# A change to a kernel

A Trainium2 kernel in Tile for eight cores. Each change is traced through the code before it is run; then its result is given, and at the end why.

## The inputs

From the reference program:

~~~python
kernel_name = 'mk_macaron_d1_jaxref_r8_b28879'
_drawn_inputs = setup_float32
def setup_float32(seed: int=0):
    np.random.seed(seed)
    _w = jnp.asarray
    def _L0_attn_setup():
        import jax, jax.numpy as jnp
        import numpy as np
        D_MODEL = 256
        D_HEAD = 128
        N_HEADS = 16
        D_LATENT = 64
        B = 2
        S = 256
        key = jax.random.key(0)
        ks = jax.random.split(key, 6)
        sc = 0.02
        return {'x': jax.random.normal(ks[0], (B, S, D_MODEL), jnp.float32), 'W_down': jax.random.normal(ks[1], (D_LATENT, D_MODEL), jnp.float32) * sc, 'W_uk': jax.random.normal(ks[2], (N_HEADS * D_HEAD, D_LATENT), jnp.float32) * sc, 'W_uv': jax.random.normal(ks[3], (N_HEADS * D_HEAD, D_LATENT), jnp.float32) * sc, 'W_q': jax.random.normal(ks[4], (N_HEADS * D_HEAD, D_MODEL), jnp.float32) * sc, 'W_o': jax.random.normal(ks[5], (D_MODEL, N_HEADS * D_HEAD), jnp.float32) * sc}
    _L0_attn_in = _L0_attn_setup()
    def _L0_ffn_setup():
        import jax, jax.numpy as jnp
        import numpy as np
        import math
        NUM_EXPERTS = 12
        TOP_K = 2
        CAP_FACTOR = 1.25
        key = jax.random.key(0)
        k0, k1, k2, k3, k4 = jax.random.split(key, 5)
        B, S, H, F = (4, 512, 256, 32)
        hidden_states = jax.random.normal(k0, (B, S, H), jnp.float32)
        gate_w = jax.random.normal(k1, (NUM_EXPERTS, H), jnp.float32) * 0.02
        w1 = jax.random.normal(k2, (NUM_EXPERTS, F, H), jnp.float32) * 0.02
        w2 = jax.random.normal(k3, (NUM_EXPERTS, H, F), jnp.float32) * 0.02
        w3 = jax.random.normal(k4, (NUM_EXPERTS, F, H), jnp.float32) * 0.02
        return dict(hidden_states=hidden_states, gate_w=gate_w, w1=w1, w2=w2, w3=w3)
    _L0_ffn_in = _L0_ffn_setup()
    _d = {'L0_attn_x': _L0_attn_in['x'], 'L0_attn_W_down': _L0_attn_in['W_down'], 'L0_attn_W_uk': _L0_attn_in['W_uk'], 'L0_attn_W_uv': _L0_attn_in['W_uv'], 'L0_attn_W_q': _L0_attn_in['W_q'], 'L0_attn_W_o': _L0_attn_in['W_o'], 'L0_ffn_gate_w': _L0_ffn_in['gate_w'], 'L0_ffn_w1': _L0_ffn_in['w1'], 'L0_ffn_w2': _L0_ffn_in['w2'], 'L0_ffn_w3': _L0_ffn_in['w3']}
    _x0 = _d['L0_attn_x']
    _d['L0_attn_x'] = jax.random.normal(jax.random.fold_in(jax.random.key(0), 1), (2, 512, 256), dtype=_x0.dtype)
    del _x0
    return _d
def setup_float32(seed=0):
    import zlib
    import numpy as np
    out = dict(_drawn_inputs(seed))
    spreads = {}
    factors = {'L0_attn_W_down': 7.206,
     'L0_attn_W_uk': 8.0,
     'L0_attn_W_uv': 6.324,
     'L0_attn_W_q': 8.0,
     'L0_attn_W_o': 6.436,
     'L0_ffn_gate_w': 8.0,
     'L0_ffn_w1': 8.0,
     'L0_ffn_w2': 8.0,
     'L0_ffn_w3': 8.0}
    for name, (base, spread) in spreads.items():
        noise = np.random.default_rng([zlib.crc32(name.encode()), seed]).standard_normal(out[name].shape)
        drawn = base * np.exp(spread * noise) if base else spread * noise
        out[name] = jnp.asarray(drawn.astype(out[name].dtype))
    for name, factor in factors.items():
        out[name] = (out[name] * factor).astype(out[name].dtype)
    return out
def setup_inputs():
    return {k: jnp.asarray(v).astype(jnp.bfloat16) for k, v in setup_float32(0).items()}
~~~

## The kernel

This version passes the check below. Lines that stand in the diff are not repeated here, as marked.

~~~python
from concourse import mybir
import concourse.bass as bass
F32 = mybir.dt.float32
F16 = mybir.dt.float16
BF = mybir.dt.bfloat16
U32 = mybir.dt.uint32
ALU = mybir.AluOpType
ACT = mybir.ActivationFunctionType
AX = mybir.AxisListType
MESH = ("core_a", "core_b", "hbm")
NEG = -1.0e30
CAP = 107.0
SHIFT = 16.0
GROUPS = [[0, 1, 2], [3, 4, 5], [6, 7]]
def input_shard_spec():
    return {
        "L0_attn_x": ("core_a", None, None),
        "L0_attn_W_q": (MESH, None),
        "L0_attn_W_uk": (MESH, None),
        "L0_attn_W_uv": (MESH, None),
        "L0_attn_W_o": (None, MESH),
    }
def kernel(tc, ins, outs):
    nc = tc.nc
    out = outs[0]
    V, S, G, T, SP = nc.vector, nc.scalar, nc.gpsimd, nc.tensor, nc.sync
    with tc.sbuf_pool(name="sb", bufs=1) as sb, tc.psum_pool(name="ps", bufs=1) as ps, tc.manual_schedule():
        def big(name):
            return ps.tile([128, 2, 512], F32, name=name, tag="big", bufs=2)
        def small(shape, dt, name):
            return ps.tile(shape, dt, name=name, tag="small", bufs=4)
# ... lines 32 to 46 stand in the diff
            out=w1n[:],
            in_=ins["L0_ffn_w1"][:, :, :].rearrange("e f d -> (e f) d").rearrange("(c p) d -> p c d", p=128),
        )
        SP.dma_start(
            out=w3n[:],
            in_=ins["L0_ffn_w3"][:, :, :].rearrange("e f d -> (e f) d").rearrange("(c p) d -> p c d", p=128),
# ... lines 53 to 59 stand in the diff
        SP.dma_start(out=wq[:], in_=ins["L0_attn_W_q"][:, :].rearrange("(h p) d -> p h d", p=128))
        wuk = st([128, 2, 64], BF, "wuk")
        SP.dma_start(out=wuk[:], in_=ins["L0_attn_W_uk"][:, :].rearrange("(h p) l -> p h l", p=128))
        won = st([128, 2, 256], BF, "won")
        SP.dma_start(out=won[:], in_=ins["L0_attn_W_o"][:, :].rearrange("(c p) d -> p c d", p=128))
        wuv = st([128, 2, 64], BF, "wuv")
        SP.dma_start(out=wuv[:], in_=ins["L0_attn_W_uv"][:, :].rearrange("(h p) l -> p h l", p=128))
        def ones_tile(shape, name, dt=BF, val=1.0, eng=V):
            t = st(shape, dt, name)
            eng.memset(t[:], val)
            return t
        def asel(t, pattern, op, fill, base, cm):
            G.affine_select(out=t, in_=t, pattern=pattern, compare_op=op, fill=fill, base=base, channel_multiplier=cm)
        idb = ones_tile([128, 128], "idb", val=0.0)
        tri = ones_tile([128, 128], "tri")
        ones128 = ones_tile([128, 128], "ones128")
        asel(idb[:], [[-1, 128]], ALU.not_equal, 1.0, 0, 1)
        one1 = ones_tile([128, 1], "one1", F32)
        pid_v = V.partition_id()
        j_v = pid_v % 4
        b4_v = nc.s_assert_within(pid_v - j_v, 0, 4, skip_runtime_bounds_check_because="pid is below 8")
        junk = st([128, 1], F32, "junk")
        S.activation(out=junk[:], in_=one1[:], func=ACT.Silu)
        colk = st([32, 32], F32, "colk")
        keyrow = st([1, 32], F32, "keyrow")
        for t in (keyrow, colk):
            G.iota(t[:], pattern=[[16, 2], [1, 4], [4, 4]], base=0, channel_multiplier=0, allow_small_or_imprecise_dtypes=True)
        iot = st([128, 2, 12], F32, "iot")
        G.iota(iot[:], pattern=[[0, 2], [1, 12]], base=0, channel_multiplier=0, allow_small_or_imprecise_dtypes=True)
        asel(tri[:], [[1, 128]], ALU.is_gt, 0.0, 0, -1)
        asel(tri[:], [[-32, 4], [0, 32]], ALU.is_ge, 0.0, 0, 1)
        selx = st([128, 32], BF, "selx")
        V.tensor_copy(out=selx[:], in_=idb[:, bass.ds(j_v * 32, 32)])
        epst = ones_tile([128, 3, 9], "epst", F32, 0.0)
        V.memset(epst[:, :, 8:9], 256e-5)
        nhalf = ones_tile([128, 1], "nhalf", F32, -0.5)
        mms = [ones_tile([128, 36], "mm%d" % i, val=0.0) for i in range(2)]
        idh = st([128, 128], F16, "idh")
        V.tensor_copy(out=idh[:], in_=idb[:])
        sel = st([24, 384], F16, "sel")
        V.tensor_tensor(
            out=sel[:].rearrange("s (e f) -> s e f", f=32),
            in0=idb[0:24, 0:12].unsqueeze(2).to_broadcast([24, 12, 32]),
            in1=idb[0:24, 12:24].unsqueeze(2).to_broadcast([24, 12, 32]),
            op=ALU.add,
        )
        sgn = ones_tile([128, 2], "sgn", F32, 0.25)
        V.memset(sgn[:, 1:2], -0.25)
        half2 = ones_tile([128, 2], "half2", F32, 0.25)
        with tc.collective(
            replica_groups=[list(range(8))],
            shared_outs=[A_all[:], M_all[:], lat_all[:], cnt1_all[:], cnt3_all[:]] + [t[:] for t in y_alls],
            sems=9,
        ) as cc:
            sA, sM, sL, s1, s3 = cc.sems[:5]
            sY = cc.sems[5:]
            def gather(dst, src, sem, pat, sizes=None):
                inc = cc.remote_dma_broadcast_einops(dst, src, remote_sem=sem, repeat=pat, sizes=sizes)
                cc.wait_inc(sem, inc, acquire=[dst])
            def fill(n, w=128):
                f = big("fill")
                for i in range(n):
# ... lines 122 to 129 stand in the diff
                G.tensor_tensor(out=rstd[:], in0=mv[:, 1:2], in1=nhalf[:], op=ALU.pow)
                return mv, rstd
            def normalize(xin, mv, rstd, name):
                xn = st([128, 256], F16, name + "xn")
                V.tensor_scalar(out=xn[:], in0=xin, scalar1=mv[:, 0:1], scalar2=rstd[:], op0=ALU.subtract, op1=ALU.mult)
                return xn
            def transposed(xn, name):
                xnT = st([128, 2, 128], F16, name + "xnT")
                tp = small([128, 2, 128], F16, name + "tp")
                for c in range(2):
# ... lines 140 to 155 stand in the diff
                V.tensor_sub(out=d[:], in0=top[:, 0:1], in1=top[:, 1:2])
                return m, d
            def count(mm, n):
                cps = small([4, 36], F32, n + "cps")
                T.matmul(cps[:], lhsT=blk[:], rhs=mm[:], start=True, stop=True)
                return cps
            def send_counts(cps, cnt_all, sem, n):
                cmy = st([4, 36], BF, n + "cmy")
                V.tensor_copy(out=cmy[:], in_=cps[:])
                gather(cnt_all[:], cmy[:], sem, "R q f -> S (R q) f")
            def weigh(m, d, rstd, n):
                hr = st([128, 1], F32, n + "hr")
                V.tensor_scalar(out=hr[:], in0=rstd[:], scalar1=0.5, scalar2=None, op0=ALU.mult)
                th = st([128, 1], F32, n + "th")
                S.activation(out=th[:], in_=d[:], func=ACT.Tanh, scale=hr[:])
                rw = st([128, 2], F32, n + "rw")
                V.scalar_tensor_tensor(out=rw[:], in0=sgn[:], scalar=th[:], in1=half2[:], op0=ALU.mult, op1=ALU.add)
                mrw = st([128, 2, 12], F16, n + "mrw")
                V.tensor_tensor(out=mrw[:], in0=m, in1=rw[:].unsqueeze(2).to_broadcast([128, 2, 12]), op=ALU.mult)
                return mrw
            def weights_T(mrw, n):
                mps = small([24, 128], F16, n + "mps")
                transp(mps[:], mrw[:].rearrange("p k e -> p (k e)"), idh[:])
                mT = st([24, 128], F16, n + "mT")
                S.copy(out=mT[:], in_=mps[:])
                return mT
            def kept(cnt_all, mm, mT, n):
                pos = small([24, 128], F32, n + "pos")
                T.matmul(pos[:], lhsT=mm[:, 12:36], rhs=tri[:], start=True, stop=False)
                T.matmul(pos[:], lhsT=cnt_all[:, 12:36], rhs=pre[:].rearrange("q k i -> q (k i)"), start=False, stop=False)
                T.matmul(pos[:], lhsT=cnt_all[:, 0:24], rhs=ones128[0:32, :], start=False, stop=True)
                cT = st([24, 128], F16, n + "cT")
                V.scalar_tensor_tensor(out=cT[:], in0=pos[:], scalar=CAP, in1=mT[:], op0=ALU.is_lt, op1=ALU.mult)
                return cT
            def hidden_mm(xnT, n, k):
                hp = small([128, 2, 128], F32, n + "hp")
                for m in range(2):
                    for c in range(2):
                        T.matmul(hp[:, m, :], lhsT=w13T[:, m, c, k * 128 : k * 128 + 128], rhs=xnT[:, c, :], start=(c == 0), stop=(c == 1))
                return hp
            def hidden_p(hp, n, k):
                h1 = st([128, 128], F32, n + "h1_%d" % k)
                S.copy(out=h1[:], in_=hp[:, 0, :])
                p = st([128, 128], F32, n + "p_%d" % k)
                V.tensor_tensor(out=p[:], in0=hp[:, 1, :], in1=h1[:], op=ALU.mult)
                return p
            def hidden_u(p, n, k):
                u = st([128, 128], F16, n + "u_%d" % k)
                S.activation(out=u[:], in_=p[:], func=ACT.Silu)
                return u
            def combine(us, cT, yp, n):
                ces = []
                for k in range(3):
# ... lines 209 to 223 stand in the diff
                for k in range(4):
                    T.matmul(
                        xtp[:, c, 32 * k : 32 * k + 32],
                        lhsT=xb[:, k, c * 128 : c * 128 + 128],
                        rhs=selx[:],
                        start=True,
# ... lines 230 to 250 stand in the diff
                wps = wpsb[:, m, 0:384].bitcast(BF).rearrange("p (c f) -> p c f", c=2)
                for c in range(2):
                    for k in range(3):
# ... lines 254 to 305 stand in the diff
                for h in range(2):
                    T.matmul(Aps[:, c, h, :], lhsT=wq[:, h, c * 128 : c * 128 + 128], rhs=wuk[:, h, :], start=True, stop=True)
            S.activation(out=A_my[:], in_=Aps[:], func=ACT.Copy, scale=128.0**-0.5)
            gather(A_all[:], A_my[:].rearrange("p c h l -> p (c h l)"), sA, "R p f -> S p R f")
            wdT = st([128, 2, 128], BF, "wdT")
# ... lines 311 to 346 stand in the diff
                T.matmul(lps[:], lhsT=wdT[:, c, :], rhs=xnT2[:, c, :], start=(c == 0), stop=(c == 1))
            lat_my = st([128, 128], F16, "lat_my")
            V.tensor_copy(out=lat_my[:], in_=lps[:])
            gather(lat_all[:], lat_my[:], sL, "R p f -> S p R f")
            qT = st([128, 8, 128], F16, "qT")
            for g in range(2):
                qps = small([128, 4, 128], F32, "qps")
                for r in range(4):
                    for c in range(2):
                        T.matmul(
                            qps[:, r, :],
                            lhsT=A_all[:, g * 4 + r, c * 128 : c * 128 + 128],
                            rhs=xnT2[:, c, :],
                            start=(c == 0),
                            stop=(c == 1),
# ... lines 362 to 390 stand in the diff
            scores(*steps[0])
            scores(*steps[1])
            lvp = small([128, 4, 64], F16, "lvp")
            for k in range(4):
                transp(lvp[:, k, :], lat[0:64, k].rearrange("p j i -> p (j i)"), idh[0:64, 0:64])
            V.tensor_copy(out=latv[:, :, 0:64], in_=lvp[:])
            def project(g):
                pairs = GROUPS[g]
                tpc = small([128, len(pairs), 128], F16, "tpc")
                for r in range(len(pairs)):
                    transp(tpc[:, r, :], cns[g][:, 2 * r : 2 * r + 2, :].rearrange("p h l -> p (h l)"), idh[:])
# ... lines 402 to 467 stand in the diff
                gather(y_alls[k][:], y[32 * k : 32 * k + 32, :], sY[k], "R (h s) f -> S (R h) s f", dict(h=4, s=8))
        outv = out[:, :, :].rearrange("b (k m s) d -> k b m (s d)", k=4, s=8)
        for k in range(4):
            (SP, S, G, SP)[k].dma_start(
                out=outv[k], in_=y_alls[k][:].rearrange("p s d -> p (s d)")
            )
~~~

## The check

Each version is built for the chip and then run in the instruction-level simulator with its race detector on. The run must end, and the outputs must be finite and agree with the reference within bounds. A version can fail by a data race, a semaphore race, a deadlock, NaN or inf, wrong values, a read of memory that it has not written, or a refusal by the build. The simulator fills memory that was never written with NaN and refuses most reads of bytes that still belong to an earlier tile. Tile gives a tile its slot at its first write; tiles of one tag take their slots in the order in which the code first writes them, while other ready work may be reordered; a deadlock over slots is found when the kernel is built.

## Change 1, to the kernel above

~~~diff
--- before.py
+++ after.py
@@ -32,15 +32,15 @@
         def st(shape, dt, name):
             return sb.tile(shape, dt, name=name)
         A_all = st([128, 8, 256], F16, "A_all")
-        M_all = st([128, 8, 256], F16, "M_all")
+        M_all = st([128, 8, 268], F16, "M_all")
         lat_all = st([128, 8, 128], F16, "lat_all")
         cnt1_all = st([32, 36], BF, "cnt1_all")
         cnt3_all = st([32, 36], BF, "cnt3_all")
         y_alls = [st([32, 8, 256], BF, "y_all%d" % k) for k in range(4)]
         xb = st([128, 4, 256], BF, "xb")
-        SP.dma_start(out=xb[:], in_=ins["L0_attn_x"][0, :, :].rearrange("(k p) d -> p k d", p=128))
+        S.dma_start(out=xb[:], in_=ins["L0_attn_x"][0, :, :].rearrange("(k p) d -> p k d", p=128))
         gw = st([12, 256], BF, "gw")
-        S.dma_start(out=gw[:], in_=ins["L0_ffn_gate_w"][:, :])
+        SP.dma_start(out=gw[:], in_=ins["L0_ffn_gate_w"][:, :])
         w1n = st([128, 3, 256], BF, "w1n")
         w3n = st([128, 3, 256], BF, "w3n")
         S.dma_start(
@@ -53,7 +53,7 @@
         )
         w2n = st([128, 2, 12, 32], BF, "w2n")
         for t in range(2):
-            SP.dma_start(out=w2n[:, t], in_=ins["L0_ffn_w2"][:, :, :].rearrange("e (p t) f -> t p e f", t=2)[t])
+            SP.dma_start(out=w2n[:, t], in_=ins["L0_ffn_w2"][:, :, :].rearrange("e (t p) f -> t p e f", t=2)[t])
         wdn = st([64, 256], BF, "wdn")
         SP.dma_start(out=wdn[:], in_=ins["L0_attn_W_down"][:, :])
         wq = st([128, 2, 256], BF, "wq")
@@ -122,8 +122,9 @@
                     T.matmul(f[:, 0, 0:w], lhsT=ones128[:], rhs=ones128[:, 0:w], start=True, stop=True)
             def transp(dst_ps, src, ident):
                 T.transpose(dst_ps, src, ident)
-            def stats(xin, i, name):
+            def stats_a(xin, i):
                 V.bn_stats(out=epst[:, i, 0:6], in_=xin)
+            def stats_b(i, name):
                 mv = st([128, 2], F32, name + "mv")
                 V.bn_aggr(out=mv[:], in_=epst[:, i, :])
                 rstd = st([128, 1], F32, name + "rstd")
@@ -140,16 +141,13 @@
                     transp(tp[:, c, :], xn[:, c * 128 : c * 128 + 128], idh[:])
                 V.tensor_copy(out=xnT[:], in_=tp[:])
                 return xnT
-            def top2(xT_, gT_, mv, mm, n):
-                lgp = small([128, 12], F32, n + "lgp")
-                for c in range(2):
-                    T.matmul(lgp[:], lhsT=xT_[:, c, :], rhs=gT_[:, c, :], start=(c == 0), stop=(c == 1))
-                lg = st([128, 12], F32, n + "lg")
-                V.scalar_tensor_tensor(out=lg[:], in0=nGs[:], scalar=mv[:, 0:1], in1=lgp[:], op0=ALU.mult, op1=ALU.add)
+            def top2(lg, mm, n, between=lambda i: None):
                 top = st([128, 8], F32, n + "top")
-                V.max(out=top[:], in_=lg[:])
+                V.max(out=top[:], in_=lg)
+                between(0)
                 idx = st([128, 8], U32, n + "idx")
-                V.max_index(out=idx[:], in_max=top[:], in_values=lg[:])
+                V.max_index(out=idx[:], in_max=top[:], in_values=lg)
+                between(1)
                 m = mm[:, 12:36].rearrange("p (k e) -> p k e", k=2)
                 V.tensor_tensor(out=m, in0=iot[:], in1=idx[:, 0:2].unsqueeze(2).to_broadcast([128, 2, 12]), op=ALU.is_equal)
                 d = st([128, 1], F32, n + "d")
@@ -209,15 +207,40 @@
                     ce = small([128, 128], F32, n + "ce")
                     T.matmul(ce[:], lhsT=sel[:, k * 128 : k * 128 + 128], rhs=cT[:], start=True, stop=True)
                     ces.append(ce)
-                for k in range(3):
-                    hs = st([128, 128], F16, n + "hs_%d" % k)
+                hss = [st([128, 128], F16, n + "hs_%d" % k) for k in range(3)]
+                for k, hs in enumerate(hss):
                     V.tensor_tensor(out=hs[:], in0=ces[k][:], in1=us[k][:], op=ALU.mult)
-                    T.matmul(yp[:], lhsT=hs[:], rhs=w2T[:, k, :], start=False, stop=(k == 2), skip_group_check=True)
+                    T.matmul(yp, lhsT=hs[:], rhs=w2T[:, k, :], start=False, stop=(k == 2), skip_group_check=True)
+                return hss
             blkf = st([128, 4], F32, "blkf")
             V.tensor_reduce(out=blkf[:], in_=idb[:].rearrange("p (q i) -> p q i", i=32), axis=AX.X, op=ALU.add)
             blk = st([128, 4], BF, "blk")
             V.tensor_copy(out=blk[:], in_=blkf[:])
-            fill(18)
+            fill(14)
+            gT = st([128, 2, 12], BF, "gT")
+            gps = small([128, 2, 16], BF, "gps")
+            for c in range(2):
+                transp(gps[:, c, 0:12], gw[:, c * 128 : c * 128 + 128], idb[0:12, 0:12])
+            V.tensor_copy(out=gT[:], in_=gps[:, :, 0:12])
+            Gs_ps = small([128, 12], F32, "Gs_ps")
+            for c in range(2):
+                T.matmul(Gs_ps[:], lhsT=ones128[:], rhs=gT[:, c, :], start=(c == 0), stop=(c == 1))
+            fill(5)
+            gcf = st([128, 2, 12], F32, "gcf")
+            V.scalar_tensor_tensor(
+                out=gcf[:],
+                in0=Gs_ps[:].unsqueeze(1).to_broadcast([128, 2, 12]),
+                scalar=-1.0 / 256.0,
+                in1=gT[:],
+                op0=ALU.mult,
+                op1=ALU.add,
+            )
+            gc = st([128, 2, 2, 12], BF, "gc")
+            V.tensor_copy(out=gc[:, 0], in_=gcf[:])
+            V.tensor_tensor(out=gc[:, 1], in0=gcf[:], in1=gc[:, 0], op=ALU.subtract)
+            def gated(ps_, lhs, start=True, stop=True):
+                for i, (c, q) in enumerate([(0, 0), (1, 0), (0, 1), (1, 1)]):
+                    T.matmul(ps_, lhsT=lhs(c), rhs=gc[:, q, c, :], start=start and i == 0, stop=stop and i == 3, skip_group_check=True)
             xT = st([128, 2, 128], BF, "xT")
             xtp = small([128, 2, 128], F32, "xtp")
             for c in range(2):
@@ -230,21 +253,12 @@
                         stop=True,
                     )
             S.copy(out=xT[:], in_=xtp[:])
-            gT = st([128, 2, 12], BF, "gT")
-            gps = small([128, 2, 16], BF, "gps")
-            for c in range(2):
-                transp(gps[:, c, 0:12], gw[:, c * 128 : c * 128 + 128], idb[0:12, 0:12])
-            V.tensor_copy(out=gT[:], in_=gps[:, :, 0:12])
             x0 = big("x0")[:, 0, 0:256]
             for k in range(4):
                 T.matmul(x0[32 * k : 32 * k + 32, :], lhsT=selx[:], rhs=xb[:, k, :], start=True, stop=True, tile_position=(0, 32 * k))
-            mv1, rstd1 = stats(x0, 0, "l1")
-            Gs_ps = small([128, 12], F32, "Gs_ps")
-            for c in range(2):
-                T.matmul(Gs_ps[:], lhsT=ones128[:], rhs=gT[:, c, :], start=(c == 0), stop=(c == 1))
-            nGs = st([128, 12], F32, "nGs")
-            S.activation(out=nGs[:], in_=Gs_ps[:], func=ACT.Copy, scale=-1.0)
-            m1, d1 = top2(xT, gT, mv1, mms[0], "r1")
+            lgp1 = small([128, 12], F32, "lgp1")
+            gated(lgp1[:], lambda c: xT[:, c, :])
+            stats_a(x0, 0)
             w13T = st([128, 2, 2, 384], BF, "w13T")
             wpsb = big("wps")
             def w13(m, wn):
@@ -254,52 +268,51 @@
                         transp(wps[:, c, k * 128 : k * 128 + 128], wn[:, k, c * 128 : c * 128 + 128], idb[:])
                 S.copy(out=w13T[:, m], in_=wps)
             w13(1, w3n)
+            ln1 = []
+            m1, d1 = top2(lgp1[:], mms[0], "r1", lambda i: ln1.extend(stats_b(0, "l1")) if i == 0 else None)
+            mv1, rstd1 = ln1
+            w13(0, w1n)
+            idf = st([128, 128], F32, "idf")
+            V.tensor_copy(out=idf[:], in_=idb[:])
+            cps1 = count(mms[0], "r1")
             xn1 = normalize(x0, mv1, rstd1, "l1")
-            cps1 = count(mms[0], "r1")
             send_counts(cps1, cnt1_all, s1, "r1")
+            fill(3)
+            xnT1 = transposed(xn1, "l1")
             mrw1 = weigh(m1, d1, rstd1, "r1")
+            w2T = st([128, 3, 256], BF, "w2T")
+            w2ps = big("w2ps")[:, 0, 0:384].bitcast(BF).rearrange("p (c h) -> p c h", c=3)
+            for c in range(3):
+                for t in range(2):
+                    transp(w2ps[:, c, t * 128 : t * 128 + 128], w2n[:, t, 4 * c : 4 * c + 4, :].rearrange("p e f -> p (e f)"), idb[:])
+            S.copy(out=w2T[:, 0], in_=w2ps[:, 0])
+            hps = [hidden_mm(xnT1, "f1", k) for k in range(3)]
             key_ps = small([32, 1], F32, "key_ps")
             T.matmul(key_ps[:], lhsT=keyrow[:], rhs=one1[0:1, :], start=True, stop=True)
             key = st([32, 1], F32, "key")
             V.tensor_copy(out=key[:], in_=key_ps[:])
             pre8 = st([32, 32], BF, "pre8")
             V.tensor_scalar(out=pre8[:], in0=colk[:], scalar1=key[:], scalar2=None, op0=ALU.is_gt)
+            ps1 = [hidden_p(hps[0], "f1", 0)]
             pre = st([32, 4, 32], BF, "pre")
             V.tensor_copy(out=pre[:], in_=pre8[:, bass.ds(pid_v * 4, 4)].unsqueeze(2).to_broadcast([32, 4, 32]))
+            V.tensor_copy(out=w2T[:, 1], in_=w2ps[:, 1])
+            ps1.append(hidden_p(hps[1], "f1", 1))
+            us1 = [hidden_u(ps1[0], "f1", 0)]
+            mT1 = weights_T(mrw1, "r1")
+            ps1.append(hidden_p(hps[2], "f1", 2))
+            V.tensor_copy(out=w2T[:, 2], in_=w2ps[:, 2])
+            us1 += [hidden_u(ps1[k], "f1", k) for k in (1, 2)]
             Ps = []
             for g, pairs in enumerate(GROUPS):
                 Ps.append([st([128, len(pairs), 2, 128], BF, "P_%d_%d" % (g, k)) for k in range(4)])
                 for k in range(1, 4):
                     G.memset(Ps[g][k][:, :, :, 0 : 32 * k], 0.0)
-            mr = ones_tile([128, 32], "mr", val=NEG)
-            for h in (0, 64):
-                asel(mr[h : h + 64, :], [[-1, 32]], ALU.is_gt, 0.0, 0, 1)
-            w13(0, w1n)
-            xnT1 = transposed(xn1, "l1")
-            mT1 = weights_T(mrw1, "r1")
-            hps = [hidden_mm(xnT1, "f1", k) for k in range(3)]
-            w2T = st([128, 3, 256], BF, "w2T")
-            w2ps = big("w2ps")[:, 0, 0:384].bitcast(BF).rearrange("p (c t h) -> p c t h", c=3, t=2)
-            for c in range(3):
-                for t in range(2):
-                    transp(w2ps[:, c, t, :], w2n[:, t, 4 * c : 4 * c + 4, :].rearrange("p e f -> p (e f)"), idb[:])
-            wm = ones_tile([128, 224], "wm", val=0.0)
-            nshift = ones_tile([128, 1], "nshift", F32, -SHIFT)
-            for h in (0, 64):
-                V.tensor_copy(out=wm[h : h + 32, 96:128], in_=idb[h : h + 32, h : h + 32])
-                V.memset(wm[h + 32 : h + 33, 128:224], 1.0)
-            ml = st([128, 128], BF, "ml")
-            off = nc.s_assert_within(96 - j_v * 32, 0, 96, skip_runtime_bounds_check_because="j is below 4")
-            V.tensor_copy(out=ml[:], in_=wm[:, bass.ds(off, 128)])
-            idf = st([128, 128], F32, "idf")
-            V.tensor_copy(out=idf[:], in_=idb[:])
-            gTf = st([128, 2, 12], F32, "gTf")
-            V.tensor_copy(out=gTf[:], in_=gT[:])
-            latv = st([128, 4, 65], BF, "latv")
-            V.memset(latv[:, :, 64:65], 1.0)
-            ps1 = [hidden_p(hps[k], "f1", k) for k in range(3)]
-            V.tensor_copy(out=w2T[:].rearrange("p c (h t) -> p c t h", t=2), in_=w2ps)
-            us1 = [hidden_u(ps1[k], "f1", k) for k in range(3)]
+            w2g_ps = small([128, 3, 12], F32, "w2g_ps")
+            for k in range(3):
+                gated(w2g_ps[:, k], lambda c: w2n[:, c, 4 * k : 4 * k + 4, :].rearrange("p e f -> p (e f)"))
+            w2g = st([128, 3, 12], F16, "w2g")
+            V.tensor_copy(out=w2g[:], in_=w2g_ps[:])
             A_my = st([128, 2, 2, 64], F16, "A_my")
             Aps = small([128, 2, 2, 64], F32, "Aps")
             for c in range(2):
@@ -311,36 +324,45 @@
             wdps = small([128, 2, 64], BF, "wdps")
             for c in range(2):
                 transp(wdps[:, c, :], wdn[:, c * 128 : c * 128 + 128], idb[0:64, 0:64])
-            yp1 = small([128, 256], F32, "yp1")
+            yp1 = big("yp1")[:, 0, 0:256]
             for k in range(4):
                 T.matmul(yp1[32 * k : 32 * k + 32, :], lhsT=selx[:], rhs=xb[:, k, :], start=True, stop=False, tile_position=(0, 32 * k), skip_group_check=True)
             cT1 = kept(cnt1_all, mms[0], mT1, "r1")
-            combine(us1, cT1, yp1, "c1")
-            mv2, rstd2 = stats(yp1[:], 1, "l2")
-            x1 = st([128, 256], F32, "x1")
-            S.copy(out=x1[:], in_=yp1[:])
-            for hh in range(2):
-                V.tensor_copy(out=wdT[:, :, hh * 64 : hh * 64 + 64], in_=wdps[:])
             woT = st([128, 2, 256], BF, "woT")
             wops = small([128, 2, 256], BF, "wops")
             for h in range(2):
                 for c in range(2):
                     transp(wops[:, h, c * 128 : c * 128 + 128], won[:, c, h * 128 : h * 128 + 128], idb[:])
-            V.tensor_copy(out=woT[:], in_=wops[:])
-            M_my = st([128, 256], F16, "M_my")
-            Mps = small([128, 256], F32, "Mps")
+            S.copy(out=woT[:], in_=wops[:])
+            hss1 = combine(us1, cT1, yp1, "c1")
+            stats_a(yp1, 1)
+            mv2, rstd2 = stats_b(1, "l2")
+            x1 = st([128, 256], F32, "x1")
+            S.copy(out=x1[:], in_=yp1)
+            for hh in range(2):
+                V.tensor_copy(out=wdT[:, :, hh * 64 : hh * 64 + 64], in_=wdps[:])
+            Gw_ps = small([128, 2, 12], F32, "Gw_ps")
             for h in range(2):
-                T.matmul(Mps[h * 64 : h * 64 + 64, :], lhsT=wuv[:, h, :], rhs=woT[:, h, :], start=True, stop=True)
+                gated(Gw_ps[:, h], lambda c: won[:, c, h * 128 : h * 128 + 128])
+            Gw = st([128, 2, 12], F16, "Gw")
+            V.tensor_copy(out=Gw[:], in_=Gw_ps[:])
+            M_my = st([128, 268], F16, "M_my")
+            Mps = small([128, 268], F32, "Mps")
+            for h in range(2):
+                T.matmul(Mps[h * 64 : h * 64 + 64, 0:256], lhsT=wuv[:, h, :], rhs=woT[:, h, :], start=True, stop=True)
+            aps2 = small([128, 268], F32, "aps")
+            aps, lg3 = aps2[:, 0:256], aps2[:, 256:268]
+            T.matmul(aps, lhsT=idf[:], rhs=x1[:], start=True, stop=False, skip_group_check=True)
+            for h in range(2):
+                T.matmul(Mps[h * 64 : h * 64 + 64, 256:268], lhsT=wuv[:, h, :], rhs=Gw[:, h, :], start=True, stop=True)
             S.copy(out=M_my[:], in_=Mps[:])
             gather(M_all[:], M_my[:], sM, "R p f -> S p R f")
             S.activation(out=junk[:], in_=x1[:, 0:1], func=ACT.Exp)
-            xn2 = normalize(yp1[:], mv2, rstd2, "l2")
-            aps2 = small([128, 2, 256], F32, "aps")
-            aps, apsT = aps2[:, 0], aps2[:, 1].rearrange("p (c t) -> p c t", c=2)
-            T.matmul(aps, lhsT=idf[:], rhs=x1[:], start=True, stop=False, skip_group_check=True)
-            for c in range(2):
-                T.matmul(apsT[:, c], lhsT=x1[:, c * 128 : c * 128 + 128], rhs=idf[:], start=False, stop=False, skip_group_check=True)
-            fill(4)
+            gated(lg3, lambda c: xT[:, c, :], start=False, stop=False)
+            for k in range(3):
+                T.matmul(lg3, lhsT=hss1[k][:], rhs=w2g[:, k, :], start=False, stop=False, skip_group_check=True)
+            xn2 = normalize(yp1, mv2, rstd2, "l2")
+            fill(5)
             xnT2 = transposed(xn2, "l2")
             lps = small([128, 128], F32, "lps")
             for c in range(2):
@@ -362,29 +384,46 @@
                         )
                 S.copy(out=qT[:, 4 * g : 4 * g + 4, :], in_=qps[:])
             fill(10)
+            wm = ones_tile([128, 224], "wm", val=0.0)
+            nshift = ones_tile([128, 1], "nshift", F32, -SHIFT)
+            for h in (0, 64):
+                V.tensor_copy(out=wm[h : h + 32, 96:128], in_=idb[h : h + 32, h : h + 32])
+                V.memset(wm[h + 32 : h + 33, 128:224], 1.0)
+            ml = st([128, 128], BF, "ml")
+            off = nc.s_assert_within(96 - j_v * 32, 0, 96, skip_runtime_bounds_check_because="j is below 4")
+            V.tensor_copy(out=ml[:], in_=wm[:, bass.ds(off, 128)])
+            latv = st([128, 4, 65], BF, "latv")
+            V.memset(latv[:, :, 64:65], 1.0)
+            mr = ones_tile([128, 32], "mr", val=NEG)
+            for h in (0, 64):
+                asel(mr[h : h + 64, :], [[-1, 32]], ALU.is_gt, 0.0, 0, 1)
             lat = st([128, 4, 4, 32], F16, "lat")
             V.tensor_copy(
                 out=lat[:].rearrange("p k j i -> p j k i"),
                 in_=lat_all[:, bass.ds(b4_v, 4), :].rearrange("p j (k i) -> p j k i", i=32),
             )
-            steps = [(g, k) for g in range(len(GROUPS)) for k in range(4)]
+            steps = [(g, ks) for g in range(len(GROUPS)) for ks in ((0,), (1,), (2, 3))]
             scs = {}
-            def scores(g, k):
-                pairs, n = GROUPS[g], 128 - 32 * k
-                sc = big("sc")
-                lk = lat[:, k].rearrange("p j i -> p (j i)")
-                for h in range(2):
-                    hp = slice(64 * h, 64 * h + 64)
-                    scv = sc[:, h, 0 : len(pairs) * n].rearrange("p (r t) -> p r t", t=n)
-                    T.matmul(scv, lhsT=lk[hp], rhs=qT[hp, pairs[0] : pairs[-1] + 1, 32 * k : 128], start=True, stop=False)
-                    T.matmul(
-                        scv[:, :, 0:32],
-                        lhsT=ml[hp, :],
-                        rhs=mr[hp, :].unsqueeze(1).to_broadcast([64, len(pairs), 32]),
-                        start=False,
-                        stop=True,
-                    )
-                scs[g, k] = sc
+            def scores(g, ks):
+                pairs, sc, at = GROUPS[g], big("sc"), 0
+                for k in ks:
+                    n = 128 - 32 * k
+                    lk = lat[:, k].rearrange("p j i -> p (j i)")
+                    scv = sc[:, :, at : at + len(pairs) * n].rearrange("p h (r t) -> p h r t", t=n)
+                    at += len(pairs) * n
+                    for h in range(2):
+                        hp = slice(64 * h, 64 * h + 64)
+                        T.matmul(scv[:, h], lhsT=lk[hp], rhs=qT[hp, pairs[0] : pairs[-1] + 1, 32 * k : 128], start=True, stop=False)
+                    for h in range(2):
+                        hp = slice(64 * h, 64 * h + 64)
+                        T.matmul(
+                            scv[:, h, :, 0:32],
+                            lhsT=ml[hp, :],
+                            rhs=mr[hp, :].unsqueeze(1).to_broadcast([64, len(pairs), 32]),
+                            start=False,
+                            stop=True,
+                        )
+                    scs[g, k] = scv
             ctxT = st([128, 8, 128], F16, "ctxT")
             ctx = {}
             cns = {}
@@ -402,68 +441,69 @@
                 V.tensor_copy(out=ctxT[:, pairs[0] : pairs[-1] + 1, :], in_=tpc[:])
                 def out_proj():
                     for r in pairs:
-                        for c in range(2):
-                            T.matmul(apsT[:, c], lhsT=M_all[:, r, c * 128 : c * 128 + 128], rhs=ctxT[:, r, :], start=False, stop=(r == 7), skip_group_check=True)
+                        T.matmul(lg3, lhsT=ctxT[:, r, :], rhs=M_all[:, r, 256:268], start=False, stop=(r == 7), skip_group_check=True)
                     for r in pairs:
-                        T.matmul(aps, lhsT=ctxT[:, r, :], rhs=M_all[:, r, :], start=False, stop=(r == 7), skip_group_check=True)
+                        T.matmul(aps, lhsT=ctxT[:, r, :], rhs=M_all[:, r, 0:256], start=False, stop=(r == 7), skip_group_check=True)
                 return out_proj
-            Pts = {}
-            for t, (g, k) in enumerate(steps):
-                pairs, n = GROUPS[g], 128 - 32 * k
+            for t, (g, ks) in enumerate(steps):
+                pairs = GROUPS[g]
                 nh = 2 * len(pairs)
-                if k == 0:
+                last = g == len(GROUPS) - 1
+                if ks[0] == 0:
                     ctx[g] = small([128, nh, 65], F32, "ctx%d" % g)
-                P = Ps[g][k]
-                S.activation(
-                    out=P[:, :, :, 32 * k : 128].rearrange("p r h t -> p h r t"),
-                    in_=scs[g, k][:, :, 0 : len(pairs) * n].rearrange("p h (r t) -> p h r t", t=n),
-                    func=ACT.Exp,
-                    bias=nshift[:],
-                )
+                for k in ks:
+                    S.activation(
+                        out=Ps[g][k][:, :, :, 32 * k : 128].rearrange("p r h t -> p h r t"),
+                        in_=scs[g, k],
+                        func=ACT.Exp,
+                        bias=nshift[:],
+                    )
                 if t + 2 < len(steps):
                     scores(*steps[t + 2])
-                if k == 1 and g > 0:
+                if ks[0] == 1 and g > 0:
                     outp = project(g - 1)
-                if k == 2 and g > 0:
-                    outp()
-                for hd in range(nh):
-                    T.matmul(
-                        ctx[g][:, hd, :],
-                        lhsT=P[:, hd // 2, hd % 2, :],
-                        rhs=latv[:, k, :],
-                        start=(k == 0 and hd == 0),
-                        stop=(k == 3 and hd == nh - 1),
-                        skip_group_check=True,
-                    )
-                if k == 3:
+                for k in ks:
+                    for hd in range(nh):
+                        T.matmul(
+                            ctx[g][:, hd, :],
+                            lhsT=Ps[g][k][:, hd // 2, hd % 2, :],
+                            rhs=latv[:, k, :],
+                            start=(k == 0 and hd == 0),
+                            stop=(k == 3 and hd == nh - 1),
+                            skip_group_check=True,
+                        )
+                    if k == 2 and g > 0:
+                        outp()
+                if ks[-1] == 3:
                     rz = st([128, nh], F32, "rz%d" % g)
                     V.reciprocal(out=rz[:], in_=ctx[g][:, :, 64])
                     cns[g] = st([128, nh, 64], F16, "cn%d" % g)
                     V.tensor_tensor(out=cns[g][:], in0=ctx[g][:, :, 0:64], in1=rz[:].unsqueeze(2).to_broadcast([128, nh, 64]), op=ALU.mult)
-                    S.activation(out=junk[:], in_=P[:, 0, 0, 96:97], func=ACT.Silu) if g == len(GROUPS) - 1 else None
+            S.activation(out=junk[:], in_=Ps[2][3][:, 0, 0, 96:97], func=ACT.Silu)
+            fill(6)
             project(len(GROUPS) - 1)()
-            x2T = st([128, 2, 128], F32, "x2T")
-            S.copy(out=x2T[:], in_=apsT)
-            mv3, rstd3 = stats(aps, 2, "l3")
+            m3, d3 = top2(lg3, mms[1], "r3", lambda i: stats_a(aps, 2) if i == 1 else None)
+            mv3, rstd3 = stats_b(2, "l3")
             x2 = st([128, 256], F32, "x2")
             S.copy(out=x2[:], in_=aps)
-            m3, d3 = top2(x2T, gTf, mv3, mms[1], "r3")
             cps3 = count(mms[1], "r3")
+            send_counts(cps3, cnt3_all, s3, "r3")
+            fill(6)
+            yp3 = big("yp3")[:, 0, 0:256]
+            T.matmul(yp3, lhsT=idf[:], rhs=x2[:], start=True, stop=False, skip_group_check=True)
             xn3 = normalize(aps, mv3, rstd3, "l3")
-            send_counts(cps3, cnt3_all, s3, "r3")
             xnT3 = transposed(xn3, "l3")
             mrw3 = weigh(m3, d3, rstd3, "r3")
             hps = [hidden_mm(xnT3, "f3", k) for k in range(3)]
+            mT3 = weights_T(mrw3, "r3")
             ps3 = [hidden_p(hps[k], "f3", k) for k in range(2)]
-            yp3 = small([128, 256], F32, "yp3")
-            T.matmul(yp3[:], lhsT=idf[:], rhs=x2[:], start=True, stop=False, skip_group_check=True)
-            mT3 = weights_T(mrw3, "r3")
+            us3 = [hidden_u(ps3[0], "f3", 0)]
+            cT3 = kept(cnt3_all, mms[1], mT3, "r3")
             ps3.append(hidden_p(hps[2], "f3", 2))
-            us3 = [hidden_u(ps3[k], "f3", k) for k in range(3)]
-            cT3 = kept(cnt3_all, mms[1], mT3, "r3")
+            us3 += [hidden_u(ps3[k], "f3", k) for k in (1, 2)]
             combine(us3, cT3, yp3, "c3")
             y = st([128, 256], BF, "y")
-            V.tensor_copy(out=y[:], in_=yp3[:])
+            V.tensor_copy(out=y[:], in_=yp3)
             for k in range(4):
                 gather(y_alls[k][:], y[32 * k : 32 * k + 32, :], sY[k], "R (h s) f -> S (R h) s f", dict(h=4, s=8))
         outv = out[:, :, :].rearrange("b (k m s) d -> k b m (s d)", k=4, s=8)
~~~

### Trace

1. Hunks in order.
- Hunk 1: `M_all` grows to 268 columns; `xb` and `gw` swap DMA queues.
- Hunk 2: `w2n` is loaded as `e (t p) f` instead of `(p t)`.
- Hunk 3: `stats` splits into `stats_a` and `stats_b`.
- Hunk 4: `top2` takes ready logits plus a `between` callback.
- Hunk 5: `combine` takes an AP and returns the `hs` tiles. New `gcf`, `gc` and `gated` follow.
- Hunks 6 and 7: `lgp1`, and `w13(0)`, `idf`, `w2ps` and hidden layers reordered, with `w2g` new.
- Hunk 7: `yp1` moves to tag "big"; `Gw` appears; `Mps` is 268 wide; `aps` and `lg3` share one bank.
- Hunk 8: mask tiles move later; scores for k=2 and k=3 share one `sc`.
- Hunk 9: the attention loop runs over `ks`; the tail is reordered and `yp3` moves to "big".

2. Is the new `w2n` layout followed by its readers? Now d = t*128+p. The transpose of `w2n[:, t, 4c:4c+4]` lands at `w2ps[:, c, t*128 : t*128+128]`, so column d is true d. `w2T[:, 0]`, `[:, 1]` and `[:, 2]` copy it straight, and the old interleaving copy is gone. 3*256 BF values fill exactly 384 fp32 words. `w2g` contracts `w2n[:, c]` against `gc[:, q, c, :]`, and `gT[:, c]` comes from `gw` columns c*128 onward: same d. Consistent.

3. Does the centred gate give the same logits? `Gs_ps` is the sum of `gT` over d, and `gcf` is gT - Gs/256, so x·gc = x·g - mean·Gs. That is what the removed `nGs*mean + lgp` formed. `gc[:, 0]` is the BF value and `gc[:, 1]` its residual; `gated` adds (c,q) = (0,0),(1,0),(0,1),(1,1), start on the first and stop on the fourth. The engine takes one PSUM input (`Gs_ps`) beside SBUF `gT`, which the Trainium skill's PSUM page allows on VectorE.

4. Is `top2` legal with PSUM input? `V.max` reads `lgp1`, and `V.max_index` has `top` in SBUF and one PSUM tensor. `between(0)` puts `bn_aggr` after `max`, not inside `max_index`. `ln1` receives two values before `mv1, rstd1 = ln1`. For r3, `stats_a(aps, 2)` runs at i==1 and `stats_b(2)` after `top2`, so `epst[:, 2]` is written before it is read.

5. Does `lg3` start correctly with start=False? `aps` is columns 0:256 and `lg3` 256:268 of `aps2`, 1072 bytes, one bank. The `aps` matmul with start=True covers 128 partitions and is first on the in-order TensorE. By the Trainium skill's PSUM page this clears bits over the whole bank in every written quadrant, so the first `gated(lg3, ...)` matmul overwrites and later ones add. No further start=True hits that bank.

6. Does `lg3` contain every term of the second router's input? The terms are xT·gc for x0, `hss1[k]`·`w2g` for the first FFN, and `ctxT`·`M_all[:, r, 256:268]` per pair. `Gw` is won^T·gc per head and `Mps[h*64.., 256:268]` is wuv^T·Gw, in the layout of columns 0:256. `M_my` is [128,268], sent whole. r runs 0..7 over the three groups. Rounding of `w2g` and `Gw` to F16 costs about 2^-12 relative; `M` was already F16. A near tie in the router could flip a token, a small risk.

7. `Mps` gets two start=True matmuls per half in one bank. The second clears only bits; columns 0:256 are finished and their data stays. The same holds for `w2g_ps[:, k]` and `Gw_ps[:, h]`, whose groups close before the next starts.

8. Tag "small", 4 slots: can TensorE stall for ever? Around `combine`, `wdps` stays live until the `wdT` copies after it. `pos` is released by `cT`, `wops` by the ScalarE copy before `combine`. Then `ce0`, `ce1`, `ce2` with `wdps` make 4. With strict rotation `ce1` would fall on the slot of `wdps`; the old order (`wdps`, `yp1`, `pos`, `ce0`, `ce1`) would have met that too and was built, so slots come from whichever is free. The old demand was higher by `yp1`.

9. Small in the first FFN: `hp0..hp2` with `key_ps` make 4, as `l1tp` goes after the `xnT1` copy and `cps1` after `cmy`. `mps` then needs one slot: `key_ps` goes at the `key` copy, `hp0` at `hidden_p(hps[0])`; neither depends on `mps`. In the tail, `hp0..hp2` and `mps` need all four. `aps2` was released by the `x2` copy and `xn3`, `cps3` by `cmy`, `l3tp` by `xnT3`, `ctx2` by `cns`, all earlier on their queues. `pos` follows `hidden_p` 0 and 1. No cycle.

10. Small in the attention loop: `aps2`, `ctx[g]`, `tpc`, and `ctx[g-1]` only until `cns[g-1]`. At most four.

11. Tag "big", 2 slots: fill(14), fill(5), `x0`, `wps`, fill(3), `w2ps`, `yp1`, fill(5), fill(10), then `sc`. fill(3) needs `x0` or `wps` gone: `xn1` is issued before, and `w13(0)` has its ScalarE copy. `w2ps` needs fill(3) finished or the other gone. `yp1` takes the slot that `w2ps` does not; the next fill takes `w2ps`'s, whose third copy `w2T[:, 2]` is earlier. `xn2` releases `yp1` before fill(10). In the tail both `sc` are read out before fill(6), and `yp3` waits on `x2`. No cycle.

12. Shared `sc`: g=0, ks=(2,3): 3*64=192 then 3*32=96, ending at 288, below 512. k=0: 384; the last group has two pairs, 128+64=192. Bank h gets k=2 start, mask add, then k=3 start, which clears bits only after the k=2 group has closed. Row tile h always goes to bank h, so two row tiles do not meet in one bank. Both exps precede `scores(t+2)` in code.

13. Loop trips: t=0 (0,(0,)) makes `ctx0`; t=4 (1,(1,)) calls `project(0)`; t=5 runs ctx k=2, `outp()`, ctx k=3, then `cns`; t=8 ends g=2, and `project(2)()` follows. `scs[g,k]` is always set two steps before.

14. Moved names: `pre` precedes `kept`; `idf` precedes `aps`; `mr`, `ml`, `nshift` and `latv` precede `scores(*steps[0])` and the exps; `gTf` and `nGs` have no reader left. `V.max(lg3)` against TensorE writes of `aps` in that bank: Tile adds the same-bank dependency. `w2T` parts are written by ScalarE and VectorE before `combine`, and Tile orders those reads.

15. Forecast: no fault found. The riskiest new access is the start=False write of `lg3`, closed by the earlier `aps` matmul with `start=True`; the remaining doubt is router rounding and unprinted lines.

Verdict before the run: it passes the check (chance of passing: 80 in 100).

### Result

The version passed the check.

## Why change 1 passed

A near version deadlocked:

~~~text
concourse.bass_interp.DeadlockException: Deadlock detected!
Tile r3mps_791 (needed by I-792, InstMatmult from kernel.py::124) is waiting for a slot of tag 'small' of pool 'ps' (bufs=4); all of that tag's slots are held by f3hp_776, f3hp_781, f3hp_786, yp3_759.
If the tiles on a line above must be live at the same time, raise bufs= for their tag or give some of them another tag.
Core 0, ins I-794, InstTensorCopy from kernel.py::178 deadlocked waiting for instruction I-792, InstMatmult from kernel.py::124 to complete in instruction I-794
[cut]
~~~

From that version to this one:

~~~diff
--- before.py
+++ after.py
@@ -490,6 +490,6 @@
             send_counts(cps3, cnt3_all, s3, "r3")
             fill(6)
-            yp3 = small([128, 256], F32, "yp3")
-            T.matmul(yp3[:], lhsT=idf[:], rhs=x2[:], start=True, stop=False, skip_group_check=True)
+            yp3 = big("yp3")[:, 0, 0:256]
+            T.matmul(yp3, lhsT=idf[:], rhs=x2[:], start=True, stop=False, skip_group_check=True)
             xn3 = normalize(aps, mv3, rstd3, "l3")
             xnT3 = transposed(xn3, "l3")
@@ -502,7 +502,7 @@
             ps3.append(hidden_p(hps[2], "f3", 2))
             us3 += [hidden_u(ps3[k], "f3", k) for k in (1, 2)]
-            combine(us3, cT3, yp3[:], "c3")
+            combine(us3, cT3, yp3, "c3")
             y = st([128, 256], BF, "y")
-            V.tensor_copy(out=y[:], in_=yp3[:])
+            V.tensor_copy(out=y[:], in_=yp3)
             for k in range(4):
                 gather(y_alls[k][:], y[32 * k : 32 * k + 32, :], sY[k], "R (h s) f -> S (R h) s f", dict(h=4, s=8))
~~~

The easiest place to break is the f3 tail. Tag `small` has `bufs=4`. `hps = [hidden_mm(xnT3, "f3", k) for k in range(3)]` takes three slots, and `mT3 = weights_T(mrw3, "r3")` now stands before the first `hidden_p`, so `r3mps` must find the fourth.

Here the line `yp3 = big("yp3")[:, 0, 0:256]` keeps it free. Each earlier `small` tile has its last reader before the call of `weights_T`, among them `aps2` the `x2` copy and `normalize`, `r3cps` the `cmy` copy, `l3tp` the `xnT3` copy.

The near version had `yp3` in `small`. Its message lists the holders: `f3hp_776`, `f3hp_781`, `f3hp_786`, `yp3_759`. `I-792`, the transpose, waited for a slot, and `I-794`, at line 178, which counts out to `S.copy(out=mT[:], in_=mps[:])`, waited for `I-792`. The `h1` copies, which must run before the multiplies that free the hidden tiles, are written after it with `S.copy`, and `yp3` is held until the final `y` copy, after `combine`. That closes the cycle.

The rule is the message's: a tile needs a free slot among those of its tag. In `big`, `yp3` needs only the `sc` and fill tiles finished, and all exps precede it.

On a chip. No chip run of this version is shown, and a pass in the simulator leaves that open.

The trace in hindsight. Step 9 decided it: "`hp0..hp2` and `mps` need all four", with the earlier tiles released; step 11 covers the new home of `yp3`. Step 9 did not spell out that the copy of `mps` stands ahead of the `h1` copies.

False: step 1, "Hunk 7: `yp1` moves to tag "big"": that is the eighth of ten hunks, and the list has nine. Step 13, "always set two steps before": the scores of t=0 and t=1 are issued before the loop. Step 15, "unprinted lines": the listing and the diff together print every line of the kernel.

Step 6's "about 2^-12 relative" is a typical size; the bound of F16 rounding is 2^-11. Step 8 inferred the slot choice from an earlier build. The pass settles the router-rounding doubt of step 6 for these inputs.

To carry over. When a PSUM evacuation is moved ahead of the reads that free other tiles of its tag, count the tiles of that tag still held at that point, long-lived accumulators included, against `bufs`.
